# A change to a kernel

A Trainium2 kernel in raw Bass. Each change is traced through the code before it is run; then its result is given, and at the end why.

## The inputs

From the reference program:

~~~python
kernel_name = 'mk_prb_d1_jaxref_r8_7e50cd'
~~~

The reference program's inputs, by name, type and shape:

~~~text
L0_attn_hidden_states: float32 [2, 1024, 512]
L0_attn_scales_q: float32 [4, 4096]
L0_attn_scales_k: float32 [4, 1024]
L0_attn_scales_v: float32 [4, 1024]
L0_attn_scales_o: float32 [32, 512]
L0_attn_qw_q: int32 [512, 4096]
L0_attn_qw_k: int32 [512, 1024]
L0_attn_qw_v: int32 [512, 1024]
L0_attn_qw_o: int32 [4096, 512]
L0_ffn_W_base: float32 [512, 512]
L0_ffn_b_base: float32 [512]
L0_ffn_W_router: float32 [8, 512]
L0_ffn_A_stack: float32 [8, 16, 512]
L0_ffn_B_stack: float32 [8, 512, 16]
~~~

## The kernel

This version passes the check below. Parts that the changes do not touch are left out, as marked.

~~~python
import concourse.bass as bass
from concourse import mybir
from contextlib import ExitStack
import numpy as np
P = 128
BATCH, TOKENS, HID = 2, 1024, 512
NT = TOKENS // P
KT = HID // P
HALF = 512
NKV, REP = 8, 4
NEXP, RANK = 8, 16
ER = NEXP * RANK
AR = ER + NEXP
ZERO = 8.0
EPS = 1e-5
SCALING = 2.0
MASKED = -3.0e38
UNITS = BATCH * NKV
STARTED = (1, 0)
PARKED = STARTED[0]
RING, TURNS = 4, 3
WARMING = (22, 8)
WEIGHT_SPAN = 125.0
WEIGHTS = ["k", "q0", "v", "q1", "q2", "q3", "o0", "o1", "o2", "o3"]
INPUTS = ["k", "q0", "v", "q1", "q2", "q3"]
PREPARED = ["o0", "o1", "q0", "k", "v", "q1", "o2", "o3", "q2", "q3"]
FIRST = "X F X T S T S T V S T V S V O O V"
EARLY = "T S F T S T V S V S T O O V V"
THIRD = "T S F T V S T S S T V V O O V"
LATE = "T T T S S F V T V T V T O V T V T S S O V T V V V"
LAST = "T F T T V F V T V T V S T O V S T V S T V S V O V F V P P"
def parts(u):
    q = lambda h, c: ("project", u, f"q{h}", c)
    out = lambda u, p, t: [("output", u, p, t), ("output", u, p, t + 1)]
    projected = [[q(1, 0)], [q(1, 1)], [q(2, 0)], [q(2, 1)], [q(3, 0)], [q(3, 1)], [], []]
    outputs = [out(u - 1, 1, 2 * n) if u else [] for n in range(4)] + [out(u, 0, 2 * n) for n in range(4)]
    if u == 0:
        linear = [[("base", STARTED[1], t), ("lora_b", STARTED[1], t)] for t in range(4, NT)]
        outputs[0:3] = [linear[0] + linear[1], linear[2], linear[3]]
    if u + 1 < UNITS:
        projected[6] = [("project", u + 1, "q0", 0)]
        projected[7] = [("project", u + 1, "k", 0), ("project", u + 1, "k", 1), ("project", u + 1, "q0", 1)]
    return projected, outputs
def unit(u):
    last = u + 1 == UNITS
    projected, outputs = parts(u)
    steps = []
    for h in range(REP):
        early = FIRST if h == 0 else THIRD if h + 1 == REP else EARLY
        for c, pattern in ((0, early), (1, LATE if h + 1 < REP else LAST)):
            n = 4 * (c + 1)
            if c == 0:
                scores = [("scores", u, h, i) for i in range(4, 8)]
            elif h + 1 < REP:
                scores = [("scores", u, h + 1, i) for i in range(4)]
            else:
                scores = [] if last else [("scores", u + 1, 0, i) for i in range(4)]
            of = {"T": [("turn", u, h, c, j) for j in range(n)], "V": [("values", u, h, c, j) for j in range(n)],
                  "S": scores, "F": projected[2 * h + c], "O": outputs[2 * h + c],
                  "P": [] if last else [("project", u + 1, "v", n) for n in range(2)],
                  "X": [("turn_v", u, n) for n in range(2)]}
            for letter in pattern.split():
                if of[letter]:
                    steps.append(of[letter].pop(0))
                if letter == "O" and of["O"] and of["O"][0][0] == "lora_b":
                    steps.append(of["O"].pop(0))
    if last:
        steps += [("output", u, 1, t) for t in range(NT)]
    return steps
def tensor_order():
    steps = [("turn_x", PARKED, 0), ("turn_x", PARKED, 1)]
    for b in STARTED:
        for t in range(NT):
            steps.append(("lora_a", b, t))
            if t + 2 < NT:
                steps.append(("turn_x", b, t + 2))
        steps += [("base", b, t) for t in range(4)] + [("turn_hidden", b, 0), ("turn_hidden", b, 1)]
        steps += [("lora_b", b, t) for t in range(4)]
        if b == PARKED:
            for t in range(4, NT):
                if t == NT - 1:
                    steps += [("turn_x", STARTED[1], 0), ("turn_x", STARTED[1], 1)]
                steps += [("base", b, t), ("lora_b", b, t)]
    steps += [("project", 0, w, c) for w in ("k", "q0", "v") for c in range(2)]
    steps += [("scores", 0, 0, i) for i in range(4)]
    for u in range(UNITS):
        steps += unit(u)
    return steps
def weight_order():
    order = {-1: [(0, w) for w in INPUTS]}
    for u in range(UNITS):
        order[u] = [(u, w) if w[0] == "o" else (u + 1, w) for w in PREPARED if w[0] == "o" or u + 1 < UNITS]
    return order
def length(step):
    kind = step[0]
    if kind == "scores":
        return 0.18 * (step[3] + 1)
    return {"project": 2.8, "values": 0.7, "output": 1.4, "lora_a": 1.4, "base": 3.2, "lora_b": 0.7}.get(kind, 0.44)
def begins(steps):
    at, t, rotated, acted = [], 0.0, {}, {}
    for s in steps:
        if s[0] == "scores":
            t = max(t, rotated[s[1], f"q{s[2]}", s[3] // 4], *(rotated[s[1], "k", c] for c in range(s[3] // 4 + 1)))
        elif s[0] == "turn":
            t = max([t] + [acted[s[1], s[2], 4 * s[3] + q] for q in range(4)])
        at.append(t)
        t += length(s)
        if s[0] == "project":
            rotated[s[1:]] = t + 6.0
        elif s[0] == "scores":
            acted[s[1:]] = t + 2.6
    return at + [t]
def behind(steps, us, *kinds):
    at = begins(steps)
    due, n = [[] for _ in at], 0
    for k, s in enumerate(steps):
        if s[0] in kinds:
            while n < len(steps) and at[n] < at[k] + length(s) + us:
                n += 1
            due[n].append(s)
    return due
def weights_due(steps, us):
    at = begins(steps)
    began = [at[steps.index(("turn_v", u, 0))] for u in range(UNITS)]
    due = [[] for _ in at]
    for u, weights in weight_order().items():
        for k, (v, w) in enumerate(weights):
            t = 24.0 + 8.0 * k if u < 0 else began[u] + WEIGHT_SPAN * PREPARED.index(w) / len(PREPARED)
            due[sum(x < t + us for x in at[:-1])].append((v, w))
    return due
def ring_places(steps):
    size = {"project": 1, "output": 1, "lora_a": 1, "base": 1}
    held, places, at = [None] * RING, {}, 0
    for s in steps:
        if s[0] == "scores":
            n = 1 if s[3] < 4 else 2
        elif s[0] in size:
            n = size[s[0]]
        else:
            continue
        if at + n > RING:
            at = 0
        places[s] = (at, n, [x for x in dict.fromkeys(held[at:at + n]) if x])
        held[at:at + n] = [s] * n
        at = (at + n) % RING
    return places | {s: places["base", *s[1:]] for s in steps if s[0] == "lora_b"}
class Seen:
    def __init__(self):
        self.known = {}
    def new(self, sem, value):
        if value <= self.known.get(sem.num, 0):
            return False
        self.known[sem.num] = value
        return True
def build_program(nc, x, scales_q, scales_k, scales_v, scales_o, qw_q, qw_k, qw_v, qw_o,
                  w_base_t, b_base, ar_t, b_t, rope_cos, rope_sin, eye, mask, expert_ids, out):
    f32, f32r, bf16 = mybir.dt.float32, mybir.dt.float32r, mybir.dt.bfloat16
    i32, u32 = mybir.dt.int32, mybir.dt.uint32
    ALU, ACT, AX = mybir.AluOpType, mybir.ActivationFunctionType, mybir.AxisListType
    STEPS = tensor_order()
    PLACES = ring_places(STEPS)
    def numbers(*kinds):
        return {s: n + 1 for n, s in enumerate(s for s in STEPS if s[0] in kinds)}
    TURNED = ("turn", "turn_v", "turn_x", "turn_hidden")
    ring_number = numbers("project", "scores", "output", "lora_a", "lora_b")
    turn_number = numbers(*TURNED)
    score_number = {s[1:]: n for s, n in numbers("scores").items()}
    read_number = numbers("output", "lora_b")
    a_number = numbers("lora_a")
    rope_number = {s[1:]: n + 1 for n, s in enumerate(s for s in STEPS if s[0] == "project" and s[2] != "v")}
    value_number = {s[1:]: n + 1 for n, s in enumerate(s for s in STEPS if s[0] == "project" and s[2] == "v")}
    head_number = {s[1:4]: n + 1 for n, s in enumerate(s for s in STEPS if s[0] == "values" and s[4] == 4 * s[3] + 3)}
    weight_number = {uw: n for n, uw in enumerate(uw for of in weight_order().values() for uw in of)}
    columns = {"k": (qw_k, scales_k, 1, 0), "v": (qw_v, scales_v, 1, 0)}
    columns |= {f"q{h}": (qw_q, scales_q, REP, h) for h in range(REP)}
    ctx = ExitStack()
    with ctx:
        def sb(name, shape, dt=f32):
            return ctx.enter_context(nc.sbuf_tensor(name, shape, dt))
        def sem(name):
            return ctx.enter_context(nc.semaphore(name))
        xnT_high = sb("xnT_high", [P, KT, TOKENS], f32r)
        xnT_low = sb("xnT_low", [P, KT, TOKENS], f32r)
        Y = sb("Y", [P, NT, HID])
# ... lines 185 to 193 left out
        probs = sb("probs", [P, prob_at[NT]])
        PT_high = sb("PT_high", [P, TURNS, HALF], f32r)
        PT_low = sb("PT_low", [P, TURNS, HALF], f32r)
        ctx_high = sb("ctx_high", [P, REP, TOKENS], f32r)
        ctx_low = sb("ctx_low", [P, REP, TOKENS], f32r)
        cos_sb = sb("cos_sb", [P, TOKENS])
        sin_sb = sb("sin_sb", [P, TOKENS])
        rope = sb("rope", [P, 4, HALF])
        rope_a, rope_b = rope[:, 0:2, :], rope[:, 2:4, :]
        raw = sb("raw", [P, 2, HID], i32)
        scl = sb("scl", [P, 2, HID])
        R_sb = sb("R_sb", [P, HALF])
        ctx_f = sb("ctx_f", [P, HALF])
        ident = sb("ident", [P, P])
        mask_row = sb("mask_row", [P, TOKENS], bf16)
        negmax = sb("negmax", [P, NT])
        sums = sb("sums", [P, NT])
# ... lines 211 to 218 left out
        ring = ctx.enter_context(nc.psum_tensor("ring", [P, RING, HALF], f32))
        turned_ps = [ctx.enter_context(nc.psum_tensor(f"turned{n}", [P, HALF], f32)) for n in range(TURNS)]
        O_ps = ctx.enter_context(nc.psum_tensor("O_ps", [P, HALF], f32))
        lin_high = ctx_high[:, :, :].rearrange("p a b -> p (a b)")
        lin_low = ctx_low[:, :, :].rearrange("p a b -> p (a b)")
        LIN = {"ar": (0, KT * AR), "b": (TOKENS + HALF, HID), "base": (KT * HID, KT * HID)}
        RAW = {"base": 0, "b": KT * HID, "ar": KT * HID + HID}
# ... lines 226 to 237 left out
        def lora_slot(t):
            return NT - 1 - t
        def hidden_place(b, n):
            if b == PARKED or n == 0:
                places = PT_high[:, n, :], PT_low[:, n, :]
            else:
                places = lin_high[:, TOKENS:TOKENS + HALF], lin_low[:, TOKENS:TOKENS + HALF]
            return [ap.rearrange("p (t n) -> p t n", t=4) for ap in places]
        VT = probs[:, prob_at[4]:prob_at[4] + TOKENS]
        xn_parked = [nc.dram_tensor(f"xn_parked{n}", (P, KT, TOKENS), f32, kind="Internal").ap() for n in range(2)]
        y_parked = nc.dram_tensor("y_parked", (P, NT, HID), f32, kind="Internal").ap()
        row_sums = nc.dram_tensor("row_sums", (4, HALF), f32, kind="Internal").ap()
# ... lines 250 to 278 left out
        a_read = sem("a_read")
# ... lines 280 to 285 left out
        lin_done = sem("lin_done")
# ... lines 287 to 295 left out
        def weight_source(u, w):
            g = u % NKV
            if w[0] == "o":
                h = g * REP + int(w[1])
                return qw_o[h * P:(h + 1) * P, :], scales_o[h:h + 1, :].to_broadcast([P, HID])
            q, s, rep, h = columns[w]
            at = slice((g * rep + h) * P, (g * rep + h + 1) * P)
            return (q.rearrange("(k p) n -> p k n", p=P)[:, :, at],
                    s.rearrange("(a k) n -> a k n", a=1)[:, :, at].to_broadcast([P, KT, P]))
        def nth(b):
            return STARTED.index(b)
        def half(c):
            return slice(c * HALF, (c + 1) * HALF)
        def place(step):
            at, n, _ = PLACES[step]
            return ring[:, at, :] if n == 1 else ring[:, at:at + n, :]
        def first_part(i):
            return (i + 1) * P // (2 if i >= 4 else 1)
        def score_place(u, h, i):
            at = PLACES["scores", u, h, i][0] * HALF + (HALF - first_part(i) if i >= 4 else 0)
            return ring[:, :, :].rearrange("p a b -> p (a b)")[:, at:at + (i + 1) * P]
        def turned_place(step):
            return turned_ps[(turn_number[step] - 1) % TURNS]
        def split_of(step):
            kind, u, *of = step
            bank = turned_place(step)[:, :]
            if kind == "turn":
                h, c, j = of
                at = slice(max(0, j - 4 * c) * P, HALF)
                return PT_high[:, j % TURNS, at], PT_low[:, j % TURNS, at], bank[:, at]
            if kind == "turn_v":
# ... lines 327 to 334 left out
        def linear_weight(name, k=None):
            (at, n), raw_at = LIN[name], RAW[name]
            if k is not None:
                n //= KT
                at, raw_at = at + k * n, raw_at + k * n
            return lin_high[:, at:at + n], lin_low[:, at:at + n], lin_raw[:, raw_at:raw_at + n]
# ... lines 341 to 346 left out
        def _(sp):
            seen = Seen()
            def load_weight(u, w):
                n = weight_number[u, w]
                if n >= 2:
                    if seen.new(w_done, n - 1):
                        sp.wait_ge(w_done, n - 1)
                src, scales = weight_source(u, w)
                dst, sdst = raw[:, n % 2, :], scl[:, n % 2, :]
                if w[0] != "o":
                    dst = dst.rearrange("p (k n) -> p k n", k=KT)
                    sdst = sdst.rearrange("p (k n) -> p k n", k=KT)
                sp.dma_start(dst, src).then_inc(w_loaded[n % 2], 16)
                sp.dma_start(sdst, scales).then_inc(w_loaded[n % 2], 16)
            def store_sums(u, h, c):
                n = head_number[u, h, c]
                if seen.new(rinv_ready, n):
                    sp.wait_ge(rinv_ready, n)
                if n > 4:
                    if seen.new(r_loaded, 16 * (n - 4)):
                        sp.wait_ge(r_loaded, 16 * (n - 4))
                sp.dma_start(row_sums[n % 4].rearrange("(p t) -> p t", p=P),
                             rinv[:, 4 * c:4 * c + 4]).then_inc(r_stored, 16)
            def load_sums(u, h, c):
                n = head_number[u, h, c]
                if seen.new(r_stored, 16 * n):
                    sp.wait_ge(r_stored, 16 * n)
                if n > 1:
                    if seen.new(ctx_made, n - 1):
                        sp.wait_ge(ctx_made, n - 1)
                else:
                    if seen.new(bias_added, BATCH * NT):
                        sp.wait_ge(bias_added, BATCH * NT)
                row = row_sums[n % 4].rearrange("(a n) -> a n", a=1)
                sp.dma_start(R_sb[:, :], row.to_broadcast([P, HALF])).then_inc(r_loaded, 16)
            def load_x(b, c):
                if b != PARKED:
                    if seen.new(y_put[c], 16):
                        sp.wait_ge(y_put[c], 16)
                tiles = slice(4 * c, 4 * c + 4)
                sp.dma_start(Y[:, tiles, :], x_tiles[b][:, tiles, :]).then_inc(y_loaded[c], 16)
            def load_rows(c):
                if c:
                    if seen.new(lin_done, 2 + KT):
                        sp.wait_ge(lin_done, 2 + KT)
                sp.dma_start(rows[c], x_tiles[STARTED[1]][:, 4 * c:4 * c + 4, :]).then_inc(rows_loaded[c], 16)
            def park_xn(c):
                need = turn_number["turn_x", PARKED, 4 * c + 3]
                if seen.new(pt_low, need):
                    sp.wait_ge(pt_low, need)
                for dst, src in zip(xn_parked, (xnT_high, xnT_low)):
                    sp.dma_start(dst[:, :, half(c)], src[:, :, half(c)].bitcast(f32)).then_inc(xn_put[c], 16)
            def park_y(c):
                need = read_number["lora_b", PARKED, 4 * c + 3]
                if seen.new(ring_read, need):
                    sp.wait_ge(ring_read, need)
                tiles = slice(4 * c, 4 * c + 4)
                sp.dma_start(y_parked[:, tiles, :], Y[:, tiles, :]).then_inc(y_put[c], 16)
            def load_parked_y(c):
                if seen.new(stored[c], 16):
                    sp.wait_ge(stored[c], 16)
                tiles = slice(4 * c, 4 * c + 4)
                sp.dma_start(Y[:, tiles, :], y_parked[:, tiles, :]).then_inc(y_loaded[c], 16)
            def store_y(b, c):
                if seen.new(ring_read, last_add[b, c]):
                    sp.wait_ge(ring_read, last_add[b, c])
                tiles = slice(4 * c, 4 * c + 4)
                sp.dma_start(out_tiles[b][:, tiles, :], Y[:, tiles, :]).then_inc(stored[c], 16)
            def store_tile(b, t):
                need = read_number["output", b * NKV + NKV - 1, 1, t]
                if seen.new(ring_read, need):
                    sp.wait_ge(ring_read, need)
                sp.dma_start(out_tiles[b][:, t:t + 1, :], Y[:, t:t + 1, :]).then_inc(stored[t // 4], 16)
            def load_first(lo, hi, loaded):
                sp.dma_start(Y[:, lo:hi, :], x_tiles[PARKED][:, lo:hi, :]).then_inc(loaded, 16)
            def load_tables():
                for dst, src in ((cos_sb[:, :], rope_cos), (sin_sb[:, :], rope_sin)):
                    sp.dma_start(dst, src).then_inc(rope_loaded, 16)
# ... lines 425 to 431 left out
            sp.dma_start(ids[:, :], expert_ids).then_inc(ids_loaded, 16)
            weights, sums = weights_due(STEPS, -8.0), behind(STEPS, 1.0, "turn")
            sums_there = behind(STEPS, 4.0, "turn")
            outputs = behind(STEPS, 0.8, "output")
            turned_now, linear = behind(STEPS, 1.5, "turn_x"), behind(STEPS, 0.8, "lora_b")
            for n in range(len(STEPS) + 1):
                for _, u, h, c, j in sums[n]:
                    if j == 0:
# ... lines 440 to 445 left out
                for _, u, p, t in outputs[n]:
                    if u + 1 == UNITS and p == 1:
                        store_tile(u // NKV, t)
                    elif u % NKV == NKV - 1 and p == 1 and t % 4 == 3:
                        store_y(u // NKV, t // 4)
                        load_parked_y(t // 4)
                for _, b, t in turned_now[n]:
                    if b == PARKED and t % 4 == 3:
                        load_rows(t // 4)
                        park_xn(t // 4)
                for _, b, t in linear[n]:
                    if b == PARKED and t % 4 == 3:
                        park_y(t // 4)
                        load_x(STARTED[1], t // 4)
                        if t == 3:
                            load_tables()
            for c in range(2):
                if seen.new(stored[c], 16 * 5):
                    sp.wait_ge(stored[c], 16 * 5)
        @block.gpsimd
        def _(pool):
            seen = Seen()
            own_count = [0]
            def own(instruction):
                instruction.then_inc(pool_own, 1)
                own_count[0] += 1
                if seen.new(pool_own, own_count[0]):
                    pool.wait_ge(pool_own, own_count[0])
            def scale_weight(u, w):
                n = weight_number[u, w]
                if seen.new(w_loaded[n % 2], 32 * (n // 2 + 1)):
                    pool.wait_ge(w_loaded[n % 2], 32 * (n // 2 + 1))
                as_float = raw[:, n % 2, :].bitcast(f32)
                own(nc.gpsimd.tensor_scalar(as_float, raw[:, n % 2, :], -ZERO, 1.0, ALU.add, ALU.mult))
                own(nc.gpsimd.tensor_tensor(out=scl[:, n % 2, :], in0=as_float, in1=scl[:, n % 2, :], op=ALU.mult))
            def split_weight(u, w):
                n, slot = weight_number[u, w], WEIGHTS.index(w)
                if u:
                    before = ("output", u - 1, int(w[1]) // 2, NT - 1) if w[0] == "o" else ("project", u - 1, w, 1)
                    if seen.new(ring_full, ring_number[before]):
                        pool.wait_ge(ring_full, ring_number[before])
                own(nc.gpsimd.tensor_scalar(W_high[:, slot, :], scl[:, n % 2, :], 0.0, 1.0, ALU.add, ALU.mult))
                nc.gpsimd.tensor_tensor(out=W_low[:, slot, :], in0=scl[:, n % 2, :],
                                        in1=W_high[:, slot, :].bitcast(f32), op=ALU.subtract).then_inc(w_done, 1)
            def load_parked_xn(c):
                need = ring_number["project", PARKED * NKV - 1, "q3", c]
                if seen.new(ring_full, need):
                    pool.wait_ge(ring_full, need)
                for dst, src in zip((xnT_high, xnT_low), xn_parked):
                    pool.dma_start(dst[:, :, half(c)], src[:, :, half(c)]).then_inc(xn_back[c], 16)
            def add_bias(b, t):
                if seen.new(lin_loaded["bias"], 16):
                    pool.wait_ge(lin_loaded["bias"], 16)
                if b == PARKED:
                    if seen.new(xn_ready, NT):
                        pool.wait_ge(xn_ready, NT)
                else:
                    if seen.new(y_loaded[t // 4], 32):
                        pool.wait_ge(y_loaded[t // 4], 32)
                nc.gpsimd.tensor_tensor(out=Y[:, t, :], in0=Y[:, t, :], in1=bias[:, :],
                                        op=ALU.add).then_inc(bias_added, 1)
            def rope_add(u, w, c):
                n = rope_number[u, w, c]
                if seen.new(rope_terms, n):
                    pool.wait_ge(rope_terms, n)
                nc.gpsimd.tensor_tensor(out=rope_a[:, n % 2, :], in0=rope_a[:, n % 2, :], in1=rope_b[:, n % 2, :],
                                        op=ALU.add).then_inc(rope_sum, 1)
            def rope_low(u, w, c):
                n = rope_number[u, w, c]
                if seen.new(rope_high_done, n):
                    pool.wait_ge(rope_high_done, n)
                high, low = (K_high, K_low) if w == "k" else (Q_high, Q_low)
                nc.gpsimd.tensor_tensor(out=low[:, half(c)], in0=rope_a[:, n % 2, :],
                                        in1=high[:, half(c)].bitcast(f32), op=ALU.subtract).then_inc(rope_done, 1)
            def context_low(u, h, c):
                if seen.new(ctx_high_done, head_number[u, h, c]):
                    pool.wait_ge(ctx_high_done, head_number[u, h, c])
                nc.gpsimd.tensor_tensor(out=ctx_low[:, h, half(c)], in0=ctx_f[:, :],
                                        in1=ctx_high[:, h, half(c)].bitcast(f32),
                                        op=ALU.subtract).then_inc(ctx_done, 1)
            nc.gpsimd.memset(mask_row[:, 0:HALF], 0.0).then_inc(zeros_ready, 1)
            weights, splits = weights_due(STEPS, 0.0), weights_due(STEPS, 4.0)
            rotated, rotated_high = behind(STEPS, 2.6, "project"), behind(STEPS, 4.7, "project")
            divided, based = behind(STEPS, 1.9, "values"), behind(STEPS, -2.5, "base")
            added = behind(STEPS, 0.0, "lora_b")
            for n in range(len(STEPS) + 1):
                for _, b, t in based[n]:
                    if b == PARKED or t < 4:
                        add_bias(b, t)
                for _, b, t in added[n]:
                    if b != PARKED and t < 4:
                        add_bias(b, t + 4)
                for _, u, w, c in rotated_high[n]:
                    if w != "v":
                        rope_low(u, w, c)
                for _, u, w, c in rotated[n]:
                    if w != "v":
                        rope_add(u, w, c)
                    if u == PARKED * NKV - 1 and w == "q3":
                        load_parked_xn(c)
                for _, u, h, c, j in divided[n]:
                    if j == 4 * c + 3:
                        context_low(u, h, c)
                for u, w in splits[n]:
                    split_weight(u, w)
                for u, w in weights[n]:
                    scale_weight(u, w)
        @block.scalar
        def _(act):
            seen = Seen()
            def copy(dst, src):
                return nc.scalar.activation(dst, src, ACT.Copy)
            def linear_weights():
                for name, src in (("ar", ar_t), ("b", b_t), ("base", w_base_t)):
                    at, n = LIN[name]
                    dst = lin_raw[:, RAW[name]:RAW[name] + n]
                    if name != "b":
                        src, dst = src.rearrange("(k p) n -> p k n", p=P), dst.rearrange("p (k n) -> p k n", k=KT)
                    act.dma_start(dst, src).then_inc(lin_loaded[name], 16)
                act.dma_start(bias[:, :], b_base.to_broadcast([P, HID])).then_inc(lin_loaded["bias"], 16)
            def linear_weight_high(name, k=None):
                high, _, src = linear_weight(name, k)
                if seen.new(lin_loaded[name], 16):
                    act.wait_ge(lin_loaded[name], 16)
                copy(high, src).then_inc(lin_high_done, 1)
            def root(b, lo, hi):
                n = norm_number[b, lo, hi]
                if seen.new(var_ready, n):
                    act.wait_ge(var_ready, n)
                nc.scalar.activation(root_var[:, lo:hi], var[:, lo:hi], ACT.Sqrt).then_inc(sqrt_done, 1)
            def lora_read(b, t):
                step = ("lora_a", b, t)
                if seen.new(ring_full, ring_number[step]):
                    act.wait_ge(ring_full, ring_number[step])
                if t >= 3:
                    need = 2 if t + 1 == NT else 1
                    if seen.new(lin_done, need):
                        act.wait_ge(lin_done, need)
                copy(lora[:, lora_slot(t), :], place(step)[:, 0:AR]).then_inc(a_read, 1)
            def route_exps(b):
                if seen.new(logits_ready, nth(b) + 1):
                    act.wait_ge(logits_ready, nth(b) + 1)
                nc.scalar.activation(route[:, 1, :, :], route[:, 0, :, :], ACT.Exp).then_inc(route_exp, 1)
            def high(*step):
                if step[0] == "turn_x" and step[1] != PARKED:
                    if seen.new(xn_put[step[2] // 4], 32):
                        act.wait_ge(xn_put[step[2] // 4], 32)
                if seen.new(turned, turn_number[step]):
                    act.wait_ge(turned, turn_number[step])
                dst, _, src = split_of(step)
                copy(dst, src).then_inc(pt_high, 1)
            def exps(u, h, i):
                n = (i + 1) * P
                if seen.new(negmax_ready, score_number[u, h, i]):
                    act.wait_ge(negmax_ready, score_number[u, h, i])
                at = slice(prob_at[i], prob_at[i] + n)
                nc.scalar.activation(probs[:, at], probs[:, at], ACT.Exp, bias=negmax[:, i:i + 1], scale=-1.0,
                                     accum_out=sums[:, i:i + 1]).then_inc(exp_done, 1)
            def value_copy(u, w, c):
                need = ring_number["project", u, w, c]
                if seen.new(ring_full, need):
                    act.wait_ge(ring_full, need)
                copy(VT[:, half(c)], place(("project", u, w, c))).then_inc(v_copied, 1)
            def rope_high(u, w, c):
                n = rope_number[u, w, c]
                if seen.new(rope_sum, n):
                    act.wait_ge(rope_sum, n)
                copy((K_high if w == "k" else Q_high)[:, half(c)], rope_a[:, n % 2, :]).then_inc(rope_high_done, 1)
            def context_high(u, h, c):
                if seen.new(ctx_made, head_number[u, h, c]):
                    act.wait_ge(ctx_made, head_number[u, h, c])
                copy(ctx_high[:, h, half(c)], ctx_f[:, :]).then_inc(ctx_high_done, 1)
            turned_now, scored = behind(STEPS, 0.1, *TURNED), behind(STEPS, 1.1, "scores")
            projected, rotated = behind(STEPS, 0.1, "project"), behind(STEPS, 4.0, "project")
            divided, low_rank = behind(STEPS, 1.2, "values"), behind(STEPS, 0.1, "lora_a")
            linear_weights()
            linear_weight_high("ar")
            root(PARKED, 0, 2)
            for n in range(len(STEPS) + 1):
                for s in turned_now[n]:
                    high(*s)
                    if s == ("turn_x", PARKED, 1):
                        root(PARKED, 2, 4)
                        linear_weight_high("b")
                    if s == ("turn_x", PARKED, 3):
                        root(PARKED, 4, 6)
                    if s == ("turn_x", PARKED, 5):
                        root(PARKED, 6, 8)
                    if s[:2] == ("turn_x", PARKED) and s[2] >= 4:
                        linear_weight_high("base", s[2] - 4)
                    if s == ("turn_hidden", PARKED, 1):
# ... lines 637 to 654 left out
        def _(dve):
            seen = Seen()
            own_count = [0]
            def own(instruction):
                instruction.then_inc(dve_own, 1)
                own_count[0] += 1
                if seen.new(dve_own, own_count[0]):
                    dve.wait_ge(dve_own, own_count[0])
            def linear_weight_low(name, k=None):
                n = 3 + k if name == "base" else list(LIN).index(name) + 1
                high, low, src = linear_weight(name, k)
                if seen.new(lin_high_done, n):
                    dve.wait_ge(lin_high_done, n)
                nc.vector.tensor_tensor(out=low, in0=src, in1=high.bitcast(f32), op=ALU.subtract).then_inc(lin_done, 1)
            def row_tile(b, t):
                return Y[:, t, :] if b == PARKED else rows[t // 4][:, t % 4, :]
            def row_stats(b, t):
                if b != PARKED:
                    if seen.new(rows_loaded[t // 4], 16):
                        dve.wait_ge(rows_loaded[t // 4], 16)
                else:
                    loaded = first_loaded[t] if t < 2 else first_loaded[2] if t in (4, 5) else y_loaded[t // 4]
                    if seen.new(loaded, 16):
                        dve.wait_ge(loaded, 16)
                own(nc.vector.bn_stats(stats[:, t, :], row_tile(b, t)))
            def norm_var(b, lo, hi):
                for t in range(lo, hi):
                    last = nc.vector.bn_aggr(mv[:, t, :], stats[:, t, :])
                own(last)
                nc.vector.tensor_scalar_add(var[:, lo:hi], mv[:, lo:hi, 1], EPS).then_inc(var_ready, 1)
            def norm_scale(b, lo, hi):
                n, cut = norm_number[b, lo, hi], slice(lo, hi)
                if seen.new(sqrt_done, n):
                    dve.wait_ge(sqrt_done, n)
                r, w = rstd[:, cut], newton[:, cut]
                own(nc.vector.reciprocal(r, root_var[:, cut]))
                own(nc.vector.tensor_tensor(out=w, in0=var[:, cut], in1=r, op=ALU.mult))
                own(nc.vector.tensor_tensor(out=w, in0=w, in1=r, op=ALU.mult))
                own(nc.vector.tensor_scalar(w, w, -0.5, 1.5, ALU.mult, ALU.add))
                own(nc.vector.tensor_tensor(out=r, in0=w, in1=r, op=ALU.mult))
            def norm_rows(b, lo, hi):
                for t in range(lo, hi):
                    row_stats(b, t)
                norm_var(b, lo, hi)
                norm_scale(b, lo, hi)
            def normalise(b, t):
                if nth(b) or t >= 2:
                    need = turn_number["turn_x", b, t - 2] if t >= 2 else turn_number["turn_x", PARKED, NT - 2 + t]
                    if seen.new(turned, need):
                        dve.wait_ge(turned, need)
                nc.vector.tensor_scalar(xn[:, t % 2, :], row_tile(b, t), mv[:, t, 0:1], rstd[:, t:t + 1],
                                        ALU.subtract, ALU.mult).then_inc(xn_ready, 1)
            def mask_rows():
                nc.vector.memset(mask_row[:, 0:TOKENS - P], 0.0)
                if seen.new(mask_loaded, 16):
                    dve.wait_ge(mask_loaded, 16)
                nc.vector.tensor_copy(mask_row[:, TOKENS - P:TOKENS], ctx_f[:, 0:P])
            def low(*step):
                if seen.new(pt_high, turn_number[step]):
                    dve.wait_ge(pt_high, turn_number[step])
                high, dst, src = split_of(step)
                nc.vector.tensor_tensor(out=dst, in0=src, in1=high.bitcast(f32), op=ALU.subtract).then_inc(pt_low, 1)
            def routing_logits(b):
                logits = route[:, 0, :, :]
                need = a_number["lora_a", b, NT - 1]
                if seen.new(a_read, need):
                    dve.wait_ge(a_read, need)
                own(nc.vector.tensor_reduce(share, router, op=ALU.max, axis=AX.X))
                nc.vector.tensor_tensor(out=logits, in0=router, in1=by_tile(share),
                                        op=ALU.subtract).then_inc(logits_ready, 1)
            def by_tile(ap):
                return ap.unsqueeze(2).to_broadcast([P, NT, NEXP])
            def over_tiles(ap):
                return ap.unsqueeze(1).to_broadcast([P, NT, NEXP])
# ... lines 729 to 757 left out
            def linear_read(b, t):
                step = ("lora_b", b, t)
                if seen.new(ring_full, ring_number[step]):
                    dve.wait_ge(ring_full, ring_number[step])
                if seen.new(bias_added, nth(b) * NT + t + 1):
                    dve.wait_ge(bias_added, nth(b) * NT + t + 1)
                nc.vector.tensor_tensor(out=Y[:, t, :], in0=place(step), in1=Y[:, t, :],
                                        op=ALU.add).then_inc(ring_read, 1)
# ... lines 766 to 780 left out
            def row_max(u, h, i):
                need = ring_number["scores", u, h, i]
                if seen.new(ring_full, need):
                    dve.wait_ge(ring_full, need)
                n = (i + 1) * P
                nc.vector.tensor_tensor_reduce(
                    probs[:, prob_at[i]:prob_at[i] + n], score_place(u, h, i), mask_row[:, TOKENS - n:TOKENS], -1.0,
                    -MASKED, ALU.add, ALU.min, negmax[:, i:i + 1]).then_inc(negmax_ready, 1)
            def row_sums_inverted(u, h, c):
                n = head_number[u, h, c]
                need = max(score_number[u, h, 4 * c + q] for q in range(4))
                if seen.new(exp_done, need):
                    dve.wait_ge(exp_done, need)
                if n > 2:
                    if seen.new(r_stored, 16 * (n - 2)):
                        dve.wait_ge(r_stored, 16 * (n - 2))
                nc.vector.reciprocal(rinv[:, 4 * c:4 * c + 4], sums[:, 4 * c:4 * c + 4]).then_inc(rinv_ready, 1)
# ... lines 798 to 810 left out
            def add(u, p, t):
                step = ("output", u, p, t)
                if seen.new(ring_full, ring_number[step]):
                    dve.wait_ge(ring_full, ring_number[step])
                if u >= PARKED * NKV:
                    if seen.new(y_loaded[t // 4], 48):
                        dve.wait_ge(y_loaded[t // 4], 48)
                nc.vector.tensor_tensor(out=Y[:, t, :], in0=place(step), in1=Y[:, t, :],
                                        op=ALU.add).then_inc(ring_read, 1)
# ... lines 820 to 827 left out
            row_stats(PARKED, 3)
            turned_now, scored = behind(STEPS, 0.8, *TURNED), behind(STEPS, 0.1, "scores")
            summed, finished = behind(STEPS, 0.9, "turn"), behind(STEPS, 0.3, "values")
            others = behind(STEPS, 0.0, "project", "output", "lora_a", "lora_b")
            for n in range(len(STEPS) + 1):
                for s in turned_now[n]:
                    low(*s)
                    if s == ("turn_x", PARKED, 1):
                        norm_var(PARKED, 2, 4)
                        norm_scale(PARKED, 2, 4)
                        normalise(PARKED, 2)
                        normalise(PARKED, 3)
                    elif s == ("turn_x", PARKED, 2):
                        row_stats(PARKED, 4)
                        row_stats(PARKED, 5)
                    elif s == ("turn_x", PARKED, 3):
                        norm_var(PARKED, 4, 6)
                        norm_scale(PARKED, 4, 6)
                        normalise(PARKED, 4)
                        normalise(PARKED, 5)
                    elif s == ("turn_x", PARKED, 4):
                        row_stats(PARKED, 6)
                        row_stats(PARKED, 7)
                    elif s == ("turn_x", PARKED, 5):
                        norm_var(PARKED, 6, 8)
                        norm_scale(PARKED, 6, 8)
                        normalise(PARKED, 6)
                        normalise(PARKED, 7)
                    elif s == ("turn_x", PARKED, NT - 1):
                        linear_weight_low("b")
                        for k in range(KT):
                            linear_weight_low("base", k)
                        mask_rows()
                    elif s[0] == "turn_x" and s[1] != PARKED and s[2] + 2 < NT:
                        normalise(s[1], s[2] + 2)
                for _, u, h, i in scored[n]:
# ... lines 864 to 870 left out
                for kind, u, *of in others[n]:
                    if kind == "output":
                        add(u, *of)
                    elif kind == "project":
                        if of[0] != "v":
                            terms(u, *of)
                    elif kind == "lora_a":
                        if of[0] == NT - 1:
                            routing_logits(u)
                            routing(u)
                    else:
                        linear_read(u, *of)
                        if u == PARKED and of[0] in (3, 5):
                            norm_rows(STARTED[1], *((0, 4) if of[0] == 3 else (4, 8)))
                        if u == PARKED and of[0] == 4:
                            normalise(STARTED[1], 0)
                            normalise(STARTED[1], 1)
        @block.tensor
        def _(pe):
            seen = Seen()
            def product(dst, pairs, start=True, stop=True):
                terms = [t for (lh, ll), (rh, rl) in pairs for t in ((lh, rh), (lh, rl), (ll, rh))]
                for n, (lhs, rhs) in enumerate(terms):
                    mm = nc.tensor.matmul(dst, lhs, rhs, start=start and n == 0, stop=stop and n == len(terms) - 1)
                return mm
            def both(high, low, *at):
                return high[at], low[at]
            def lin(name, lo=0, hi=None):
                at, size = LIN[name]
                hi = size if hi is None else hi
                return lin_high[:, at + lo:at + hi], lin_low[:, at + lo:at + hi]
            def take_ring(step):
                for before in PLACES[step][2]:
                    if before[0] == "scores":
                        need = score_number[before[1:]]
                        if seen.new(negmax_ready, need):
                            pe.wait_ge(negmax_ready, need)
                    elif before[0] == "project" and before[2] == "v":
                        need = value_number[before[1:]]
                        if seen.new(v_copied, need):
                            pe.wait_ge(v_copied, need)
                    elif before[0] == "project":
                        need = rope_number[before[1:]]
                        if seen.new(rope_terms, need):
                            pe.wait_ge(rope_terms, need)
                    elif before[0] == "lora_a":
                        if seen.new(a_read, a_number[before]):
                            pe.wait_ge(a_read, a_number[before])
                    else:
                        need = read_number["lora_b", *before[1:]] if before[0] == "base" else read_number[before]
                        if seen.new(ring_read, need):
                            pe.wait_ge(ring_read, need)
            def take_turned(step):
                if turn_number[step] > TURNS:
                    need = turn_number[step] - TURNS
                    if seen.new(pt_low, need):
                        pe.wait_ge(pt_low, need)
            def has_turned(*step):
                if seen.new(pt_low, turn_number[step]):
                    pe.wait_ge(pt_low, turn_number[step])
            def turn_x(b, t):
                if seen.new(xn_ready, nth(b) * NT + t + 1):
                    pe.wait_ge(xn_ready, nth(b) * NT + t + 1)
                take_turned(("turn_x", b, t))
                for k in range(KT):
                    mm = nc.tensor.transpose(turned_place(("turn_x", b, t))[:, k * P:(k + 1) * P],
                                             xn[:, t % 2, k * P:(k + 1) * P], ident[:, :])
                mm.then_inc(turned, 1)
            def lora_a(b, t):
                step = ("lora_a", b, t)
                has_turned("turn_x", b, t)
                if seen.new(lin_done, 1):
                    pe.wait_ge(lin_done, 1)
                take_ring(step)
                tile = slice(t * P, (t + 1) * P)
                product(place(step)[:, 0:AR], [(both(xnT_high, xnT_low, slice(None), k, tile),
                                                lin("ar", k * AR, (k + 1) * AR)) for k in range(KT)])\
                    .then_inc(ring_full, 1)
            def base(b, t):
                if seen.new(lin_done, 2 + KT):
                    pe.wait_ge(lin_done, 2 + KT)
                take_ring(("base", b, t))
                ps, tile = place(("base", b, t)), slice(t * P, (t + 1) * P)
                product(ps, [(both(xnT_high, xnT_low, slice(None), k, tile), lin("base", k * HID, (k + 1) * HID))
                             for k in range(KT)], stop=False)
            def lora_b(b, t):
                has_turned("turn_hidden", b, t // 4)
                product(place(("lora_b", b, t)), [(both(*hidden_place(b, t // 4), slice(None), t % 4), lin("b"))],
                        start=False)\
                    .then_inc(ring_full, 1)
            def turn_hidden(b, n):
                step = ("turn_hidden", b, n)
                if seen.new(hidden_ready, nth(b) + 1):
                    pe.wait_ge(hidden_ready, nth(b) + 1)
                take_turned(step)
                for t in range(4):
                    mm = nc.tensor.transpose(turned_place(step)[:, t * P:(t + 1) * P],
                                             hidden[:, lora_slot(4 * n + t), :], ident[:, :])
                mm.then_inc(turned, 1)
            def project(u, w, c):
                step = ("project", u, w, c)
                if seen.new(w_done, weight_number[u, w] + 1):
                    pe.wait_ge(w_done, weight_number[u, w] + 1)
                take_ring(step)
                if u >= PARKED * NKV:
                    if seen.new(xn_back[c], 32):
                        pe.wait_ge(xn_back[c], 32)
                slot = WEIGHTS.index(w)
                product(place(step), [(both(W_high, W_low, slice(None), slot, slice(k * P, (k + 1) * P)),
                                       both(xnT_high, xnT_low, slice(None), k, half(c))) for k in range(KT)])\
                    .then_inc(ring_full, 1)
            def turn_v(u, n):
                step = ("turn_v", u, n)
                need = value_number[u, "v", n]
                if seen.new(v_copied, need):
                    pe.wait_ge(v_copied, need)
                take_turned(step)
                for t in range(4):
                    at = slice((4 * n + t) * P, (4 * n + t + 1) * P)
                    mm = nc.tensor.transpose(turned_place(step)[:, t * P:(t + 1) * P], VT[:, at], ident[:, :])
                mm.then_inc(turned, 1)
            def scores(u, h, i):
                step = ("scores", u, h, i)
                for c in range(i // 4 + 1):
                    if seen.new(rope_done, rope_number[u, "k", c]):
                        pe.wait_ge(rope_done, rope_number[u, "k", c])
                need = rope_number[u, f"q{h}", i // 4]
                if seen.new(rope_done, need):
                    pe.wait_ge(rope_done, need)
                take_ring(step)
                ps = score_place(u, h, i)
                n, tile = (i + 1) * P, slice(i * P, (i + 1) * P)
                cut = first_part(i)
                banks = [(0, cut)] + ([(cut, n)] if n > cut else [])
                for lhs, keys, first, last in ((Q_high, K_high, True, False), (Q_high, K_low, False, False),
                                               (Q_low, K_high, False, True)):
                    for lo, hi in banks:
                        mm = nc.tensor.matmul(ps[:, lo:hi], lhs[:, tile], keys[:, lo:hi], start=first, stop=last)
                mm.then_inc(ring_full, 1)
            def turn(u, h, c, j):
                step = ("turn", u, h, c, j)
                need = max(score_number[u, h, 4 * c + q] for q in range(4))
                if seen.new(exp_done, need):
                    pe.wait_ge(exp_done, need)
                take_turned(step)
                for q in range(max(0, j - 4 * c), 4):
                    at = prob_at[4 * c + q] + j * P
                    mm = nc.tensor.transpose(turned_place(step)[:, q * P:(q + 1) * P], probs[:, at:at + P],
                                             ident[:, :])
                mm.then_inc(turned, 1)
            def values(u, h, c, j):
                has_turned("turn", u, h, c, j)
                if j == 0:
                    has_turned("turn_v", u, 0)
                    has_turned("turn_v", u, 1)
                    n = head_number[u, h, c]
                    if n > 1:
                        if seen.new(ctx_made, n - 1):
                            pe.wait_ge(ctx_made, n - 1)
                last = j == 4 * c + 3
                at = slice(max(0, j - 4 * c) * P, HALF)
                mm = product(O_ps[:, at], [(both(V_high, V_low, slice(None), j),
                                            both(PT_high, PT_low, slice(None), j % TURNS, at))],
                             start=j == 0, stop=last)
                if last:
                    mm.then_inc(o_full, 1)
            def output(u, p, t):
                step = ("output", u, p, t)
                heads = (2 * p, 2 * p + 1)
                for h in heads:
                    need = weight_number[u, f"o{h}"] + 1
                    if seen.new(w_done, need):
                        pe.wait_ge(w_done, need)
                    if seen.new(ctx_done, head_number[u, h, t // 4]):
                        pe.wait_ge(ctx_done, head_number[u, h, t // 4])
                take_ring(step)
                tile = slice(t * P, (t + 1) * P)
                product(place(step), [(both(ctx_high, ctx_low, slice(None), h, tile),
                                       both(W_high, W_low, slice(None), WEIGHTS.index(f"o{h}"))) for h in heads])\
                    .then_inc(ring_full, 1)
            def warm_up(n):
                if seen.new(zeros_ready, 1):
                    pe.wait_ge(zeros_ready, 1)
                for _ in range(n):
                    nc.tensor.matmul(ring[:, RING - 1, :], mask_row[:, 0:P], mask_row[:, 0:HALF], start=True, stop=True)
            warm_up(WARMING[0])
            if seen.new(eye_loaded, 16):
                pe.wait_ge(eye_loaded, 16)
            for kind, *of in STEPS:
                if kind == "turn_x":
                    turn_x(*of)
                    if of == [PARKED, 1]:
                        warm_up(WARMING[1])
                elif kind == "lora_a":
                    lora_a(*of)
                elif kind == "base":
                    base(*of)
                elif kind == "lora_b":
                    lora_b(*of)
                elif kind == "turn_hidden":
                    turn_hidden(*of)
                elif kind == "project":
                    project(*of)
                elif kind == "turn_v":
                    turn_v(*of)
                elif kind == "scores":
                    scores(*of)
                elif kind == "turn":
                    turn(*of)
                elif kind == "values":
                    values(*of)
                elif kind == "output":
                    output(*of)
def rope_tables():
    inv = (1.0 / np.float32(10000.0) ** (np.arange(0, P, 2, dtype=np.float32) / np.float32(P))).astype(np.float32)
    freqs = np.arange(TOKENS, dtype=np.float32)[None, :] * inv[:, None]
    scale = float(P) ** -0.25
    cos, sin = np.cos(freqs.astype(np.float64)) * scale, np.sin(freqs.astype(np.float64)) * scale
    return np.concatenate([cos, cos]).astype(np.float32), np.concatenate([sin, -sin]).astype(np.float32)
def kernel(**inputs):
    import concourse.bacc as bacc
    from concourse.bass_utils import run_bass_kernel_spmd
    a = {n.split("_", 2)[2]: np.asarray(v) for n, v in inputs.items()}
    cos, sin = rope_tables()
    arrays = {
        "x": a["hidden_states"],
        "scales_q": a["scales_q"], "scales_k": a["scales_k"], "scales_v": a["scales_v"], "scales_o": a["scales_o"],
        "qw_q": a["qw_q"], "qw_k": a["qw_k"], "qw_v": a["qw_v"], "qw_o": a["qw_o"],
        "w_base_t": a["W_base"].T,
        "b_base": a["b_base"].reshape(1, HID),
        "ar_t": np.concatenate([a["A_stack"].reshape(ER, HID), a["W_router"]]).T,
        "b_t": a["B_stack"].transpose(0, 2, 1).reshape(ER, HID),
        "rope_cos": cos, "rope_sin": sin,
        "eye": np.eye(P, dtype=np.float32),
        "mask": np.triu(np.full((P, P), MASKED, np.float32), 1),
        "expert_ids": np.tile(np.arange(NEXP, dtype=np.float32), (P, 1)),
    }
    arrays = {f"in_{n}": np.ascontiguousarray(v) for n, v in arrays.items()}
    nc = bacc.Bacc("TRN2", target_bir_lowering=False, num_devices=1)
    args = [nc.dram_tensor(n, v.shape, mybir.dt.from_np(v.dtype), kind="ExternalInput").ap() for n, v in arrays.items()]
    out = nc.dram_tensor("out", (BATCH, TOKENS, HID), mybir.dt.float32, kind="ExternalOutput").ap()
    build_program(nc, *args, out)
    r = run_bass_kernel_spmd(nc, [arrays], core_ids=[0])
    return r.results[0]["out"]
~~~

## The check

Each version is built for the chip and then run in the instruction-level simulator with its race detector on. The run must end, and the outputs must be finite and agree with the reference within bounds. A version can fail by a data race, a semaphore race, a deadlock, NaN or inf, wrong values, a read of memory that it has not written, or a refusal by the build. The simulator fills memory that was never written with NaN and refuses most reads of bytes that still belong to an earlier tile.

## Change 1, to the kernel above

~~~diff
--- before.py
+++ after.py
@@ -19,7 +19,7 @@
 STARTED = (1, 0)
 PARKED = STARTED[0]
 RING, TURNS = 4, 3
-WARMING = (22, 8)
+WARMING = (22, 8, 4)
 WEIGHT_SPAN = 125.0
 WEIGHTS = ["k", "q0", "v", "q1", "q2", "q3", "o0", "o1", "o2", "o3"]
 INPUTS = ["k", "q0", "v", "q1", "q2", "q3"]
@@ -527,14 +527,16 @@
             weights, splits = weights_due(STEPS, 0.0), weights_due(STEPS, 4.0)
             rotated, rotated_high = behind(STEPS, 2.6, "project"), behind(STEPS, 4.7, "project")
             divided, based = behind(STEPS, 1.9, "values"), behind(STEPS, -2.5, "base")
-            added = behind(STEPS, 0.0, "lora_b")
+            added = behind(STEPS, 0.0, "lora_a")
             for n in range(len(STEPS) + 1):
                 for _, b, t in based[n]:
-                    if b == PARKED or t < 4:
+                    if b == PARKED:
                         add_bias(b, t)
+                    elif t < 4:
+                        add_bias(b, t + 4)
                 for _, b, t in added[n]:
-                    if b != PARKED and t < 4:
-                        add_bias(b, t + 4)
+                    if b != PARKED and t >= 4:
+                        add_bias(b, t - 4)
                 for _, u, w, c in rotated_high[n]:
                     if w != "v":
                         rope_low(u, w, c)
@@ -1061,6 +1063,8 @@
                     turn_x(*of)
                     if of == [PARKED, 1]:
                         warm_up(WARMING[1])
+                    elif of[0] == PARKED and of[1] > 1:
+                        warm_up(WARMING[2])
                 elif kind == "lora_a":
                     lora_a(*of)
                 elif kind == "base":
~~~

### Trace

1. The diff, in order.
- `WARMING = (22, 8, 4)` adds a third count. `WARMING[0]` and `WARMING[1]` keep their values.
- GpSimd: `added` now follows "lora_a" steps instead of "lora_b". For the batch that is not PARKED (b=0), base steps t<4 now bias Y tile t+4, and lora_a steps t>=4 bias tile t-4. This touches Y, `bias`, `bias_added` and `y_loaded`.
- TensorE: after `turn_x(1, t)` for t=2..7, `warm_up(4)` writes PSUM `ring[:, 3, :]` and reads `mask_row[:, 0:512]`. Its only wait is `zeros_ready` 1.

2. GpSimd order. The consumer `linear_read(b, t)` waits `bias_added` >= nth(b)*8 + t + 1, so the increments must come in tile order. PARKED gives 1..8 through base steps 0..7, as before. For b=0, lora_a 4, 5, 6, 7 give tiles 0..3, values 9..12. Base 0..3 then give tiles 4..7, values 13..16.

Can base 0 overtake lora_a 7? Lora_a 7 is due at its end, which is the index of base 0. Base 0 is due at 3.2 - 2.5 = 0.7 after its own start, one index later. The order is tiles 0..7, with eight increments as before.

3. Does the earlier bias block Pool for ever? `add_bias(0, 0)` waits `y_loaded[0]` 32 and tile 4 waits `y_loaded[1]` 32. Those come from `load_x(0, c)`, which waits `y_put[c]`, set by `park_y(c)` after `ring_read` of PARKED lora_b 4c+3. Those lora_b reads need only `bias_added` 4 and 8, which Pool has already issued. No cycle shows here. The `y_loaded` wait also orders the load before the add, so this half of the change holds.

4. Ring places for the opening steps. turn_x takes no ring bank. The steps are turn_x 0, 1, lora_a 0, turn_x 2, lora_a 1, turn_x 3, lora_a 2, turn_x 4, lora_a 3, turn_x 5, lora_a 4, turn_x 6, lora_a 5, turn_x 7, lora_a 6, 7. With RING=4, lora_a 0..3 take banks 0..3, and 4..7 take 0..3 again.

5. Added warm-ups, by trip. After turn_x 2, 3 and 4, bank 3 holds nothing but earlier warm-up output, and lora_a 3 later overwrites it in TensorE order with `start`. Those three trips harm nothing in the ring.

After turn_x 5, bank 3 holds the lora_a 3 result. Its reader is ScalarE: `copy(lora[:, lora_slot(t), :], place(step)[:, 0:AR]).then_inc(a_read, 1)`, gated by `ring_full` 4. The warm-up writes columns 0..511 of that bank, so it covers the 136 columns being read.

6. Does any wait put `a_read` 4 before that warm-up? turn_x 5 waits `xn_ready` 6 and, through `take_turned`, `pt_low` 3. `pt_low` 3 rests on `pt_high` 3, the copy of turn_x 2. `xn_ready` 6 comes from `normalise(PARKED, 5)`, which rests on `turned` of turn_x 3 and on `root(PARKED, 4, 6)`, queued on ScalarE right after the copy of turn_x 3. All of these precede lora_a 3 itself, so none can imply its read. `take_ring` on lora_a 7 waits `a_read` 4, but lies later in the queue. Nothing orders the write against the read.

The Trainium skill's PSUM page says a TensorE write and a ScalarE access in one bank and quadrant collide and must be guarded by semaphore. If the write comes first, zeros replace the low-rank products and logits of tile 3.

7. The next trip, after turn_x 6, waits `pt_low` 4 and `xn_ready` 7. These rest on the copy of turn_x 3, on `turned` of turn_x 4 and on `root(PARKED, 6, 8)`, queued after the copy of turn_x 5. The position of lora_read 3 relative to that root lies in left-out ScalarE lines, so this trip is left open.

8. The operand `mask_row`. After `low` of turn_x 7, VectorE runs `mask_rows()`, whose `memset(mask_row[:, 0:TOKENS - P], 0.0)` has no wait on TensorE. `low` rests on `turned` 8, incremented by the last transpose of turn_x 7, before its warm-up issues. The five `linear_weight_low` calls between wait only on ScalarE. So the memset and the last warm-up's reads of columns 0..511 are unordered too. The bytes are zero either way, but the accesses still race.

9. Weighing. The bias reordering closes. The earliest fault is the bank 3 write after turn_x 5 against ScalarE's read of lora_a 3, unordered on every schedule. The `mask_row` pair is second. Wrong values could follow from the first, but the race detector should report the unordered accesses first. The forecast is a data race.

Verdict before the run: it fails with a data race (chance of passing: 3 in 100).

### Result

The version failed with a data race.

~~~text
PsumBankConflict: PSUM bank conflict (core 0): Activation READ(ring) and the earlier PE WRITE(ring) both use PSUM bank 3, partitions 0-31, and nothing orders them: the earlier instruction is PE instruction #118 and engine Activation is only synchronized with PE instructions through #110.
Prior Instruction I-12351 :  PE Matmult out=[dt.float32@ring_set+1536:[[2048, 128], [1, 512]]] in=[dt.bfloat16@mask_row_set:[[1024, 128], [1, 512]], dt.bfloat16@mask_row_set:[[1024, 128], [1, 128]]] start_tensor_calc=True stop_tensor_calc=True tile_size=(128, 128) tile_position=(0, 0) 
Current Instruction I-3677 : ACT Activation wait:S[lin_done]>=1 out=[dt.float32@probs_set+4064:[[4608, 128], [1, 136]]] in=[dt.float32@ring_set+1536:[[2048, 128], [1, 136]], 0, 1, 0] func=ActivationFunctionType.Copy  update:S[a_read]++1
~~~

## Trying a fix

Step 6 found this: PE #118 is the fourth `warm_up` matmul after turn_x 5, while Activation's wait reaches #110, the last matmul of lora_a 3. The bank must be one already released. Step 8's `mask_row` memset is the second slip, mended too.

~~~diff
--- before.py
+++ after.py
@@ -708,5 +708,5 @@
                                         ALU.subtract, ALU.mult).then_inc(xn_ready, 1)
             def mask_rows():
-                nc.vector.memset(mask_row[:, 0:TOKENS - P], 0.0)
+                nc.vector.memset(mask_row[:, HALF:TOKENS - P], 0.0)
                 if seen.new(mask_loaded, 16):
                     dve.wait_ge(mask_loaded, 16)
@@ -1051,9 +1051,9 @@
                                        both(W_high, W_low, slice(None), WEIGHTS.index(f"o{h}"))) for h in heads])\
                     .then_inc(ring_full, 1)
-            def warm_up(n):
+            def warm_up(n, bank=RING - 1):
                 if seen.new(zeros_ready, 1):
                     pe.wait_ge(zeros_ready, 1)
                 for _ in range(n):
-                    nc.tensor.matmul(ring[:, RING - 1, :], mask_row[:, 0:P], mask_row[:, 0:HALF], start=True, stop=True)
+                    nc.tensor.matmul(ring[:, bank, :], mask_row[:, 0:P], mask_row[:, 0:HALF], start=True, stop=True)
             warm_up(WARMING[0])
             if seen.new(eye_loaded, 16):
@@ -1065,5 +1065,7 @@
                         warm_up(WARMING[1])
                     elif of[0] == PARKED and of[1] > 1:
-                        warm_up(WARMING[2])
+                        step = ("lora_a", PARKED, of[1] - 1)
+                        take_ring(step)
+                        warm_up(WARMING[2], PLACES[step][0])
                 elif kind == "lora_a":
                     lora_a(*of)
~~~

After turn_x t the next step is lora_a t-1. Its `take_ring` wait now precedes the warm-up, which writes only that released bank; lora_a then overwrites it in queue order, needing no further `a_read` count. GpSimd's memset already zeroes columns 0 to 511, so VectorE need not rewrite what the warm-ups read. The remaining risk is a left-out line that uses `mask_row`, or a fault hidden in the bias reordering; both look small. Chance of passing: 91 in 100.

The patched version passed the check.

The run confirms that the patched version passes in the simulator (not run on a chip). The patch cures the fault: all six warm-up trips stay. The first three write banks that no ring step has used yet, and the last three write banks whose reader `take_ring` has waited for. It gives up filling the wait for `a_read` 1, 2 and 3 after turn_x 5, 6 and 7, since that wait now comes before the filler. The `mask_row` hunk was not tested alone.

## Why change 1 failed

By the Trainium skill's PSUM page, a TensorE write and a ScalarE read in one bank and quadrant need a semaphore between them, whatever the values written. Before the change the last warm-up followed `turn_x` 1, so no `lora_a` result was yet in the ring. A chip would be exposed to a collision, or to zeros replacing the products (not run).

The trace in hindsight. Step 6 decided it, with the same write and read that the message names. Step 3 is false in "need only `bias_added` 4 and 8": `linear_read` also waits `ring_full` for its step; TensorE supplies that, so no cycle follows. The patched version keeps the bias reordering, which bears out step 3's conclusion for the check.

Step 7 rested on left-out ScalarE lines and stays open for the failing version. Step 8's second race holds by the code, but no message shows it. The patched version lacks it: the filler reads columns 0 to 511 of `mask_row`, and VectorE's memset now starts at column 512, so the last trip's reads and that write share no bytes.

To carry over. When filler matmuls are added or moved later in the TensorE order, check which live result occupies their PSUM bank by then and whether a wait covers its reader on another engine; also check who next writes the filler's operand.
